# A change to a kernel

A Trainium2 kernel in Tile for eight cores. Each change is traced through the code before it is run; then its result is given, and at the end why.

## The inputs

From the reference program:

~~~python
kernel_name = 'mk_rec_standalone_d1_rec_40f637'
_drawn_inputs = setup_float32
def setup_float32(seed: int = 0):
    np.random.seed(seed)
    _w = jnp.asarray
    def _rec_inputs():
        import jax
        import jax.numpy as jnp
        _rk = jax.random.key(0)
        r_x = 7.22013e-05 + 1.00017 * jax.random.normal(jax.random.fold_in(_rk, 1), (4096, 512), jnp.float32)
        return r_x
    r_x = _rec_inputs()
    def _L0_rec_setup():
        import jax, jax.numpy as jnp
        import numpy as np
        IN, H1, H2, H3, H4, OUT = (512, 2048, 2048, 1024, 512, 1)
        key = jax.random.key(0)
        ks = jax.random.split(key, 12)
        def lin(k, fan_in, fan_out):
            bound = 1.0 / np.sqrt(fan_in)
            k1, k2 = jax.random.split(k)
            W = jax.random.uniform(k1, (fan_out, fan_in), jnp.float32, -bound, bound)
            b = jax.random.uniform(k2, (fan_out,), jnp.float32, -bound, bound)
            return (W, b)
        x = jax.random.normal(ks[0], (16384, IN), jnp.float32)
        cross_w = jnp.ones((IN,), jnp.float32)
        cross_b = jnp.zeros((IN,), jnp.float32)
        W1, b1 = lin(ks[1], IN, H1)
        W2, b2 = lin(ks[2], H1, H2)
        W3, b3 = lin(ks[3], H2, H3)
        W4, b4 = lin(ks[4], H3, H4)
        Wo, bo = lin(ks[5], H4, OUT)
        return {'x': x, 'cross_w': cross_w, 'cross_b': cross_b, 'W1': W1, 'b1': b1, 'W2': W2, 'b2': b2, 'W3': W3, 'b3': b3, 'W4': W4, 'b4': b4, 'Wo': Wo, 'bo': bo}
    _L0_rec_all = _L0_rec_setup()
    _L0_rec_in = {k: v for k, v in _L0_rec_all.items() if k in ('cross_w', 'cross_b', 'W1', 'b1', 'W2', 'b2', 'W3', 'b3', 'W4', 'b4', 'Wo', 'bo', )}
    del _L0_rec_all
    return {
        "r_x": r_x,
        "L0_rec_cross_w": _L0_rec_in["cross_w"],
        "L0_rec_cross_b": _L0_rec_in["cross_b"],
        "L0_rec_W1": _L0_rec_in["W1"],
        "L0_rec_b1": _L0_rec_in["b1"],
        "L0_rec_W2": _L0_rec_in["W2"],
        "L0_rec_b2": _L0_rec_in["b2"],
        "L0_rec_W3": _L0_rec_in["W3"],
        "L0_rec_b3": _L0_rec_in["b3"],
        "L0_rec_W4": _L0_rec_in["W4"],
        "L0_rec_b4": _L0_rec_in["b4"],
        "L0_rec_Wo": _L0_rec_in["Wo"],
        "L0_rec_bo": _L0_rec_in["bo"],
    }
def setup_float32(seed=0):
    import zlib
    import numpy as np
    out = dict(_drawn_inputs(seed))
    spreads = {'L0_rec_cross_w': (1.0, 0.2), 'L0_rec_cross_b': (0.0, 0.8)}
    factors = {'L0_rec_b1': 27.041, 'L0_rec_b2': 8.0, 'L0_rec_b3': 8.0, 'L0_rec_b4': 4.327}
    for name, (base, spread) in spreads.items():
        noise = np.random.default_rng([zlib.crc32(name.encode()), seed]).standard_normal(out[name].shape)
        drawn = base * np.exp(spread * noise) if base else spread * noise
        out[name] = jnp.asarray(drawn.astype(out[name].dtype))
    for name, factor in factors.items():
        out[name] = (out[name] * factor).astype(out[name].dtype)
    return out
def setup_inputs():
    return {k: jnp.asarray(v).astype(jnp.bfloat16) for k, v in setup_float32(0).items()}
~~~

## The kernel

This version passes the check below.

~~~python
from concourse import mybir
BF = mybir.dt.bfloat16
F32 = mybir.dt.float32
ACT = mybir.ActivationFunctionType
ALU = mybir.AluOpType
ET = mybir.EngineType
P = 128
T = 512
H = 256
def input_shard_spec():
    return {"r_x": (("core_a", "core_b", "hbm"), None)}
def kernel(tc, ins, outs):
    nc = tc.nc
    out = outs[0]
    x = ins["r_x"]
    W1, W2, W3, W4 = [ins["L0_rec_W%d" % i] for i in (1, 2, 3, 4)]
    with (
        tc.sbuf_pool(name="const", bufs=1) as cp,
        tc.sbuf_pool(name="raw", bufs=6) as rp,
        tc.sbuf_pool(name="sums", bufs=2) as sp,
        tc.sbuf_pool(name="first", bufs=4) as gp,
        tc.sbuf_pool(name="left", bufs=1) as lp,
        tc.sbuf_pool(name="right", bufs=2) as ip,
        tc.sbuf_pool(name="small", bufs=1) as qp,
        tc.sbuf_pool(name="tmp", bufs=2) as tp,
        tc.sbuf_pool(name="scl", bufs=4) as hp,
        tc.psum_pool(name="ps", bufs=8) as pp,
        tc.manual_schedule(),
    ):
        def bank(dtype=F32, n=T, p=P):
            return pp.tile([p, n], dtype, name="ps", tag="ps")
        def four(t, o, n):
            return t[:, o : o + 4 * n].rearrange("p (k n) -> p k n", k=4)
        xh = ip.tile([P, 8 * T], BF, name="right12", tag="right12")
        xT = [four(xh, s * 4 * H, H) for s in (0, 1)]
        w1 = []
        wlow = rp.tile([P, 8 * T], BF, name="wlow", tag="raw")
        whigh = rp.tile([P, 8 * T], BF, name="whigh", tag="raw")
        def load_w1(r, n):
            t = four(whigh, 4 * (r - 1024), n) if n == T else four(wlow, 4 * r, n)
            nc.sync.dma_start_transpose(out=t, in_=W1[r : r + n, :])
            for m in range(n // P):
                w1.append(t[:, :, m * P : (m + 1) * P])
        nc.sync.dma_start_transpose(out=xT[0][:], in_=x[0:H, :])
        load_w1(0, 256)
        nc.sync.dma_start_transpose(out=xT[1][:], in_=x[H:T, :])
        load_w1(256, 256)
        load_w1(512, 256)
        load_w1(768, 256)
        load_w1(1024, 512)
        load_w1(1536, 512)
        raws = []
        for Wl, pairs in ((W2, 8), (W3, 4)):
            for i in range(pairs):
                t = rp.tile([P, 16, 2 * P], BF, name="raw", tag="raw")
                nc.sync.dma_start_transpose(out=t[:], in_=Wl[i * 256 : (i + 1) * 256, :])
                raws.append(t)
        w4 = rp.tile([P, 8, T], BF, name="w4", tag="raw")
        nc.sync.dma_start_transpose(out=w4[:], in_=W4[:, :])
        crow = cp.tile([8, P], BF, name="crow")
        nc.gpsimd.dma_start(out=crow[0:4, :], in_=ins["L0_rec_cross_w"][:].rearrange("(k p) -> k p", p=P))
        nc.gpsimd.dma_start(out=crow[4:8, :], in_=ins["L0_rec_cross_b"][:].rearrange("(k p) -> k p", p=P))
        ident = cp.tile([64, 64], BF, name="ident")
        nc.gpsimd.memset(ident[:], 1.0)
        nc.gpsimd.affine_select(
            out=ident[:], in_=ident[:], compare_op=ALU.is_equal, fill=0.0, base=0,
            pattern=[[-1, 64]], channel_multiplier=1,
        )
        prow = cp.tile([64, P], BF, name="prow")
        off = {}
        r = 0
        for n in ("b1", "b2", "b3", "b4", "Wo"):
            v = ins["L0_rec_" + n]
            src = v[:, :].flatten() if n == "Wo" else v[:]
            k = src.shape[0] // P
            nc.gpsimd.dma_start(out=prow[r : r + k, :], in_=src.rearrange("(k p) -> k p", p=P))
            off[n] = r
            r += k
        npar = r
        bo = cp.tile([1, 1], BF, name="bo")
        nc.gpsimd.dma_start(out=bo[:], in_=ins["L0_rec_bo"][:].unsqueeze(1))
        z = cp.tile([P, T], BF, name="z")
        nc.vector.memset(z[:], 0.0)
        warm = bank()
        for _ in range(6):
            nc.tensor.matmul(warm[:], lhsT=z[:, 0:P], rhs=z[:], start=True, stop=True)
        zf = cp.tile([P, 1], F32, name="zf")
        nc.scalar.activation(zf[:], z[:, 0:1], ACT.Relu)
        cps = bank(BF, 8)
        nc.tensor.transpose(cps[:], crow[:], ident[0:8, 0:8])
        cwb = cp.tile([P, 8], BF, name="cwb")
        nc.vector.tensor_copy(cwb[:], cps[:])
        cbb = cwb[:, 4:8]
        nc.tensor.matmul(warm[:, 0:H], lhsT=z[:, 0:P], rhs=z[:, 0:H], start=True, stop=True)
        cbf = cp.tile([P, 4], F32, name="cbf")
        nc.vector.tensor_copy(cbf[:], cps[:, 4:8])
        xl = ip.tile([P, 8 * T // 2], F32, name="right12", tag="right12")
        xw1 = xl[:, 0:T].rearrange("p (s t) -> p s t", s=2)
        l1t = xl[:, T : 3 * T]
        h0 = [four(xh, (2 + s) * 4 * H, H) for s in (0, 1)]
        def cross(s):
            xw = bank()
            for k in range(4):
                nc.tensor.matmul(xw[:, 0:H], lhsT=cwb[:, k : k + 1].to_broadcast([P, P]), rhs=xT[s][:, k, :], start=k == 0, stop=k == 3)
            return xw
        def widen(s, xw):
            nc.scalar.activation(xw1[:, s, :], xw[:, 0:H], ACT.Identity, bias=1.0)
        def scale(s, ks):
            for k in ks:
                t = hp.tile([P, H], F32, name="h0t", tag="h0t")
                nc.vector.tensor_tensor(out=t[:], in0=xw1[:, s, :], in1=xT[s][:, k, :], op=ALU.mult)
                if k:
                    nc.scalar.activation(h0[s][:, k, :], t[:], ACT.Identity, bias=cbf[:, k : k + 1])
                else:
                    nc.gpsimd.tensor_scalar(
                        out=h0[s][:, k, :], in0=t[:], scalar1=cbf[:, k : k + 1], scalar2=None, op0=ALU.add
                    )
        par = cp.tile([P, 64], F32, name="par")
        parb = cp.tile([P, 64], BF, name="parb")
        def params():
            pt = bank(BF, 64)
            nc.tensor.transpose(pt[:, :npar], prow[:npar, :], ident[:npar, :npar])
            nc.vector.tensor_copy(par[:, :npar], pt[:, :npar])
            return pt
        c1 = cp.tile([P, 2], F32, name="c1")
        def l1(j, s, rhs):
            ps = bank()
            for m in (0, 1):
                for k in range(4):
                    nc.tensor.matmul(
                        ps[:, m * H : (m + 1) * H], lhsT=w1[2 * j + m][:, k, :], rhs=rhs[s][:, k, :],
                        start=m == k == 0, stop=k == 3, skip_group_check=True,
                    )
            return ps
        def l1_bias():
            ps = bank(n=2)
            for m in (0, 1):
                for k in range(4):
                    nc.tensor.matmul(
                        ps[:, m : m + 1], lhsT=w1[m][:, k, :], rhs=cbb[:, k : k + 1], start=k == 0, stop=k == 3,
                        skip_group_check=True,
                    )
            return ps
        def l1_unscaled(ps, s):
            t = l1t[:, s * T : (s + 1) * T].rearrange("p (m t) -> p m t", m=2)
            nc.vector.tensor_tensor(
                out=t, in0=ps[:].rearrange("p (m t) -> p m t", m=2),
                in1=xw1[:, s : s + 1, :].to_broadcast([P, 2, H]), op=ALU.mult,
            )
            return t
        def half(h, m, c):
            return h[:, m // 2, 2 * c + m % 2, :]
        def l1_evac(src, j, s, bias):
            for m in (0, 1):
                nc.scalar.activation(
                    half(h1, 2 * j + m, s), src[:, m * H : (m + 1) * H], ACT.Relu,
                    bias=bias[:, m : m + 1],
                )
        def l1_b(j):
            b = off["b1"] + 2 * j
            return par[:, b : b + 2]
        FORMS = (
            (0, 0, 1, 1, ALU.add), (1, 0, 0, 0, ALU.subtract), (0, 0, 0, 1, ALU.add), (1, 0, 1, 1, ALU.add),
            (0, 1, 1, 1, ALU.subtract),
        )
        class Right:
            def __init__(self, h, d):
                self.h, self.d = h, d
                self.in12 = None
                self.one = {}
            def t13(self, j):
                nc.vector.tensor_tensor(
                    out=self.d[:, j, 0:2, :], in0=self.h[:, j, 2:4, :], in1=self.h[:, j, 0:3:2, :], op=ALU.subtract
                )
            def t2(self, j):
                nc.vector.tensor_tensor(
                    out=self.d[:, j, 2, :], in0=self.h[:, j, 3, :], in1=self.d[:, j, 0, :], op=ALU.subtract
                )
            def t4(self, j):
                nc.vector.tensor_tensor(
                    out=self.d[:, j, 3, :], in0=self.h[:, j, 1, :], in1=self.d[:, j, 2, :], op=ALU.subtract
                )
            def tops(self, j):
                return [(512, lambda: self.t13(j)), (256, lambda: self.t2(j)), (256, lambda: self.t4(j))]
            def tsum(self, j):
                for n, fn in self.tops(j):
                    fn()
            def ops12(self, k0, k1, lo, hi, eng):
                if self.in12 is None:
                    self.in12 = ip.tile([P, 8 * T], BF, name="right12", tag="right12")[:].rearrange(
                        "p (x k n t) -> p x k n t", x=2, k=4, n=4
                    )
                if k1 > k0 + 1:
                    o = self.in12[:, lo, k0:k1]
                    h = self.h[:, 2 * k0 : 2 * k1, lo, :].rearrange("p (k r) (c t) -> p k r c t", r=2, c=2)
                else:
                    o = self.in12[:, lo:hi, k0]
                    h = self.h[:, 2 * k0 : 2 * k1, lo:hi, :].rearrange("p r x (c t) -> p x r c t", c=2)
                return self.four(o, h, eng)
            def ops(self, x, k0, k1, eng):
                if x not in self.one:
                    n = "right%d" % x
                    self.one[x] = (ip if x == 5 else lp).tile([P, 4 * T], BF, name=n, tag=n)[:].rearrange("p (k n t) -> p k n t", k=4, n=4)
                d = self.d[:, 2 * k0 : 2 * k1, {5: 0, 4: 3}[x], :].rearrange("p (k r) (c t) -> p k r c t", r=2, c=2)
                return self.four(self.one[x][:, k0:k1], d, eng)
            def inner12(self, *a):
                for n, fn in self.ops12(*a):
                    fn()
            def four(self, o, b, eng):
                n = o.shape[1] * P
                sub = lambda o, x, y: lambda: eng.tensor_tensor(out=o, in0=x, in1=y, op=ALU.subtract)
                return [
                    (2 * n, sub(o[:, :, 0:2, :], b[:, :, :, 1, :], b[:, :, 0, :, :])),
                    (n, sub(o[:, :, 2, :], b[:, :, 1, 1, :], o[:, :, 0, :])),
                    (n, sub(o[:, :, 3, :], b[:, :, 1, 0, :], o[:, :, 2, :])),
                ]
        h1 = cp.tile([P, 8, 4, H], BF, name="h1")
        da, db = [cp.tile([P, 8, 4, H], BF, name=n) for n in ("da", "db")]
        R1 = Right(h1, da)
        class WSums:
            def __init__(self, t):
                self.t, self.n = t, t.shape[1] // 2
                self.s = {}
                self.a = [[t[:, c::2, r * P : (r + 1) * P] for c in (0, 1)] for r in (0, 1)]
            def sum(self, n, eng):
                pool = gp if n == 1 else sp
                self.s[n] = pool.tile([P, 8, P], BF, name="s%d" % n, tag="s%d" % n)
                a, s = self.a, self.get
                i0, i1, op = {
                    1: lambda: (a[1][0], a[1][1], ALU.add), 2: lambda: (s(1), a[0][0], ALU.subtract),
                    3: lambda: (a[0][0], a[1][0], ALU.subtract), 4: lambda: (a[0][1], s(2), ALU.subtract),
                }[n]()
                eng.tensor_tensor(out=s(n), in0=i0, in1=i1, op=op)
            def get(self, n):
                return self.s[n][:, : self.n, :]
        class Left:
            def __init__(self, wa, wb, kind, tag=None, place=None):
                self.w, self.kind = (wa, wb), kind
                self.x = x = 2 if kind == 12 else 1
                tag = tag or "left%d" % kind
                if place is None:
                    place = (ip if tag == "left5" else lp).tile([P, 4 * x * T], BF, name=tag, tag=tag)[:]
                self.s = place.rearrange(
                    "p (n k x m) -> p n k x m", n=4, k=4, x=x
                )
            def a(self, i, r):
                w = self.w[i]
                if self.kind == 5:
                    return w.get(1)[:, r::2, :].unsqueeze(2)
                m, lo = {4: (P, 1), 2: (0, 1)}.get(self.kind, (0, 0))
                t = w.t[:, :, m : m + P].rearrange("p (k r x) m -> p r k x m", r=2, x=2)
                return t[:, r, :, lo : lo + self.x, :]
            def sum(self, n, eng):
                s, a = self.s, self.a
                i0, i1, op = {
                    1: lambda: (a(1, 0), a(1, 1), ALU.add), 2: lambda: (s[:, 0], a(0, 0), ALU.subtract),
                    3: lambda: (a(0, 0), a(1, 0), ALU.subtract), 4: lambda: (a(0, 1), s[:, 1], ALU.subtract),
                }[n]()
                eng.tensor_tensor(out=s[:, n - 1], in0=i0, in1=i1, op=op)
        COL, STEP, HOP = 0.000512, 0.068, 0.1
        def cost(n):
            return STEP + n * 0.00052
        class Flow:
            def __init__(self, ve):
                self.pe, self.ve, self.ae = 0.0, ve, 0.0
                self.jobs, self.outs, self.n, self.free, self.spare, self.direct = [], [], 0, True, 0.2, False
            def job(self, key, n, fn, at=0.0, prio=0):
                self.chain(key, [(n, fn)], at, prio)
            def chain(self, key, ops, at=0.0, prio=0, n=None, after=()):
                if n is None:
                    self.n += 1
                    n = self.n
                self.jobs.append((prio, n, key, cost(ops[0][0]), at, ops, after))
                self.jobs.sort(key=lambda j: j[:2])
            def run(self, j):
                self.jobs.remove(j)
                prio, n, key, c, at, ops, after = j
                self.need(*after)
                ops[0][1]()
                self.ve = max(self.ve, at) + c
                if ops[1:]:
                    self.chain(key, ops[1:], self.ve + 0.13, prio, n)
            def need(self, *keys):
                while True:
                    todo = [j for j in self.jobs if j[2] in keys]
                    if not todo:
                        return
                    self.run(min(todo, key=lambda j: (j[4] > self.ve, j[0], j[1])))
            def fill(self, upto):
                while self.jobs:
                    ready = [j for j in self.jobs if j[4] <= self.ve and not any(i[2] in j[6] for i in self.jobs)]
                    if not ready:
                        at = min(j[4] for j in self.jobs if j[4] > self.ve)
                        if at >= upto:
                            return
                        self.ve = at
                        continue
                    if self.ve + ready[0][3] > upto + 0.05 * len(self.jobs) - 0.15:
                        return
                    self.run(ready[0])
            def vec(self, r, n, out, in0, in1, op=ALU.add):
                if not self.direct:
                    self.fill(r)
                nc.vector.tensor_tensor(out=out, in0=in0, in1=in1, op=op)
                self.ve = max(self.ve, r) + cost(n)
            def copy(self, o, i, r=None):
                r = max(r or 0.0, self.pe) + HOP
                if self.free:
                    self.flush(r)
                nc.scalar.copy(o, i)
                n = i.shape[-1]
                self.ae = max(self.ae, r) + 0.05 + n * 0.00083
                return self.ae + HOP
            def out(self, r, fn, then, late):
                self.outs.append((r, fn, then, late))
                self.outs.sort(key=lambda o: o[0])
            def emit(self, o):
                self.outs.remove(o)
                t, fn, then, late = o
                fn()
                self.ae = max(self.ae, t) + 0.37
                then(self.ae + HOP)
            def flush(self, r):
                while self.outs and max(self.ae, self.outs[0][0]) + 0.37 <= r - self.spare:
                    self.emit(self.outs[0])
            def flush_ready(self):
                while self.outs and self.outs[0][0] <= self.pe:
                    self.emit(self.outs[0])
            def flush_late(self):
                for o in [o for o in self.outs if o[3]]:
                    self.emit(o)
            def flush_all(self, late=True):
                for o in [o for o in self.outs if late or not o[3]]:
                    self.emit(o)
        F = Flow(0.0)
        def f32t(name):
            return tp.tile([P, H], F32, name=name, tag=name)
        def small(name):
            return qp.tile([P, P], F32, name=name, tag=name)
        def matmuls(ps, lhs, rhs, ks, n, start):
            for k in ks:
                nc.tensor.matmul(
                    ps, lhsT=lhs(k), rhs=rhs(k), start=start and k == 0, stop=k == n - 1, skip_group_check=True
                )
                F.pe += rhs(k).shape[-1] * COL
        def inner(x, X, L, R, i):
            al, ar, bl, br = [X[p][:, q * P : (q + 1) * P] for p in "ab" for q in (0, 1)]
            lone = x in (2, 4)
            S = lambda n: lambda k: L.s[:, n - 1, k, i, :]
            A = lambda p, r: lambda k: L.a(p, r)[:, k, i, :]
            src = R.d[:, :, 0, :] if x == 5 else R.d[:, :, 3, :] if x == 4 else R.h[:, :, x - 1, :]
            B = lambda r, c: lambda k: src[:, 2 * k + r, c * P : (c + 1) * P]
            D = lambda n: lambda k: (R.one[x] if x > 2 else R.in12[:, x - 1])[:, k, {1: 0, 3: 1, 2: 2, 4: 3}[n], :]
            f, u2 = [small("%s%d" % (n, x)) for n in ("f", "w")]
            mul = lambda ps, lhs, rhs, start=False: matmuls(ps, lhs, rhs, range(4), 4, start)
            pu = qp.tile([P, H if lone else P], F32, name="u%d" % x, tag="u%d" % x)
            u1 = pu[:, P:H] if lone else pu[:]
            mul(bl, A(0, 0), B(0, 0), lone)
            F.copy(pu[:, 0:P] if lone else al, bl)
            yield
            mul(ar, S(1), D(1))
            F.copy(f[:], ar)
            yield
            mul(bl, S(2), D(2))
            F.copy(u1, bl)
            yield
            mul(al, A(0, 1), B(1, 0))
            yield
            if not lone:
                mul(ar, S(4), B(1, 1))
                F.vec(F.pe + HOP, P, ar, u1, ar)
                yield
            mul(bl, S(3), D(3))
            t = F.copy(u2[:], bl)
            yield
            if lone:
                mul(ar, S(4), B(1, 1))
                yield
            mul(bl, A(1, 1), D(4))
            if lone:
                F.vec(F.pe + HOP, H, X["a"], pu[:], X["a"])
            F.vec(max(t, F.pe + HOP), P, br, u2[:], f[:])
            yield
        class Pair:
            def __init__(self, key, ws, R, hn, i, b0, X):
                self.key, self.ws, self.R, self.hn, self.i, self.X = key, ws, R, hn, i, X
                self.lo, self.hi = 2 * i, 2 * i + 1
                self.bl, self.bh = [par[:, b0 + m : b0 + m + 1] for m in (self.lo, self.hi)]
                self.t = {}
                self.at = {}
                self.start2 = True
                self.place = {}
            def mul(self, m, ps, start, ks=None):
                ws, h, d, t = self.ws, self.R.h, self.R.d, self.ws.t
                s = {3: 4, 5: 1, 6: 2, 7: 3}.get(m)
                F.need((self.key, s))
                lhs = {
                    1: lambda k: t[:, 2 * k, 0:P], 2: lambda k: t[:, 2 * k + 1, 0:P],
                    4: lambda k: t[:, 2 * k + 1, P : 2 * P],
                }.get(m, lambda k: ws.get(s)[:, k, :])
                rhs = {
                    1: lambda k: h[:, k, 0, :], 2: lambda k: h[:, k, 1, :], 3: lambda k: h[:, k, 3, :],
                    4: lambda k: d[:, k, 3, :], 5: lambda k: d[:, k, 0, :], 6: lambda k: d[:, k, 2, :],
                    7: lambda k: d[:, k, 1, :],
                }[m]
                matmuls(ps, lhs, rhs, ks or range(ws.n), ws.n, start)
            def out(self, r, c, src, t):
                def fn():
                    nc.scalar.activation(
                        self.place.get((r, c), half(self.hn, self.hi if r else self.lo, c)), src, ACT.Relu,
                        bias=self.bh if r else self.bl,
                    )
                F.out(t, fn, lambda t: self.done(r, c, t), (r, c) == (1, 0))
            def done(self, r, c, t):
                pass
            def hold(self, n):
                self.t[n] = f32t("c%d" % n)
                self.at[n] = F.copy(self.t[n][:], self.X[1 if n > 5 else n], None)
            def add(self, r, c, n, src, t):
                y = hp.tile([P, H], F32, name="y", tag="h0t")
                F.vec(max(t, self.at[n]), H, y[:], self.t[n][:], src)
                self.out(r, c, y[:], F.ve + HOP + 0.3)
            def step(self, m, part=None):
                n = self.ws.n
                ks = {None: range(n), 0: range(n // 2), 1: range(n // 2, n)}[part]
                X = self.X[{1: 1, 5: 5, 2: 2, 6: 1, 3: 5, 7: 1, 4: 1}[m]]
                self.mul(m, X, m in (1, 5) or m == 2 and self.start2, ks)
                if part == 0:
                    return
                if m in (6, 7):
                    self.hold(m)
                if m == 3:
                    self.add(0, 1, 6, X, F.pe + HOP)
                if m == 7:
                    self.add(1, 1, 7, self.t[5][:], 0.0)
                if m == 4:
                    self.out(1, 0, X, F.pe + HOP)
        x0w = cross(0)
        widen(0, x0w)
        p00 = l1(0, 0, xT)
        x1w = cross(1)
        p01 = l1(0, 1, xT)
        scale(0, (0, 1))
        widen(1, x1w)
        scale(0, (2, 3))
        scale(1, (0,))
        pt = params()
        scale(1, (1, 2, 3))
        pb1 = l1_bias()
        b = off["b1"]
        nc.vector.tensor_tensor(out=c1[:], in0=pb1[:], in1=par[:, b : b + 2], op=ALU.add)
        nc.vector.tensor_copy(parb[:, :npar], pt[:, :npar])
        J = 3
        h2 = cp.tile([P, 8, 4, H], BF, name="h2")
        scratch = h2[:].rearrange("p j n t -> p (j n) t")
        lsum = scratch[:, 10:15, :].rearrange("p n (k m) -> p n k m", k=2)
        rsum = scratch[:, 0:10, :].rearrange("p (a k) t -> p a k t", k=2)
        la = [[w1[2 * J + r][:, c::2, :] for c in (0, 1)] for r in (0, 1)]
        for n in (3, 2, 0, 4, 1):
            f = FORMS[n]
            nc.gpsimd.tensor_tensor(out=lsum[:, n], in0=la[f[0]][f[1]], in1=la[f[2]][f[3]], op=f[4])
        def l1_rsums():
            for o, s0, k0, s1, k1, op in ((0, 0, 0, 1, 1, ALU.add), (1, 0, 1, 0, 0, ALU.subtract), (2, 1, 0, 1, 1, ALU.subtract)):
                nc.vector.tensor_tensor(out=rsum[:, o], in0=h0[s0][:, k0::2, :], in1=h0[s1][:, k1::2, :], op=op)
            nc.vector.tensor_tensor(
                out=scratch[:, 6:10, :], in0=h0[0][:], in1=h0[1][:], op=ALU.add
            )
        def l1_mul(n, ps, start):
            lhs, rhs = {
                1: (lsum[:, 0], rsum[:, 0]), 2: (lsum[:, 3], h0[0][:, 0::2, :]), 3: (la[0][0], rsum[:, 2]),
                4: (la[1][1], rsum[:, 1]), 5: (lsum[:, 2], h0[1][:, 1::2, :]),
                6: (lsum[:, 1], [rsum[:, 3, 0, :], rsum[:, 4, 0, :]]), 7: (lsum[:, 4], [rsum[:, 3, 1, :], rsum[:, 4, 1, :]]),
            }[n]
            for k in (0, 1):
                nc.tensor.matmul(
                    ps[:, 0:H], lhsT=lhs[:, k, :], rhs=rhs[k] if n > 5 else rhs[:, k, :],
                    start=start and k == 0, stop=k == 1, skip_group_check=True,
                )
        def l1_out(r, c, src):
            m = 2 * J + r
            b = off["b1"] + m
            nc.scalar.activation(half(h1, m, c), src, ACT.Relu, bias=par[:, b : b + 1])
        r0 = l1_unscaled(p00, 0)
        r1 = l1_unscaled(p01, 1)
        l1_evac(l1(1, 0, h0), 1, 0, l1_b(1))
        l1_evac(r0.rearrange("p m t -> p (m t)"), 0, 0, c1)
        l1_evac(l1(2, 0, h0), 2, 0, l1_b(2))
        l1_evac(r1.rearrange("p m t -> p (m t)"), 0, 1, c1)
        l1_rsums()
        e1, e2 = l1(1, 1, h0), l1(2, 1, h0)
        pb, pa, pc = bank(), bank(), bank()
        c, q, v = [hp.tile([P, H], F32, name=n, tag="h0t")[:] for n in ("lc", "lq", "lv")]
        l1_mul(2, pb, True)
        l1_mul(5, pa, True)
        l1_mul(1, pc, True)
        nc.scalar.copy(c, pb[:, 0:H])
        nc.vector.tensor_tensor(out=q, in0=c, in1=pa[:, 0:H], op=ALU.add)
        nc.vector.tensor_tensor(out=v, in0=pc[:, 0:H], in1=q, op=ALU.subtract)
        l1_evac(e1, 1, 1, l1_b(1))
        l1_evac(e2, 2, 1, l1_b(2))
        e = l1(4, 0, h0)
        l1_mul(4, pb, False)
        l1_mul(3, pa, False)
        l1_out(1, 0, pb[:, 0:H])
        l1_out(0, 1, pa[:, 0:H])
        l1_evac(e, 4, 0, l1_b(4))
        R1.tsum(0)
        R1.tsum(1)
        l1_evac(l1(4, 1, h0), 4, 1, l1_b(4))
        l1_mul(7, pb, False)
        l1_mul(6, pa, False)
        for r, ps in ((0, pb), (1, pa)):
            u = hp.tile([P, H], F32, name="lu", tag="h0t")
            nc.vector.tensor_tensor(out=u[:], in0=v, in1=ps[:, 0:H], op=ALU.add)
            l1_out(r, r, u[:])
        R1.tsum(2)
        R1.tsum(4)
        R1.tsum(3)
        W = [WSums(r) for r in raws] + [WSums(w4[:, :, 0 : 2 * P])]
        first, second = Left(W[0], W[1], 1, "left5"), Left(W[0], W[1], 2, "right4")
        R1.inner12(0, 1, 0, 1, nc.gpsimd)
        R1.inner12(1, 2, 0, 1, nc.gpsimd)
        BANKS = {4: "1a 5a 1b 2a 5b 4a", 5: "1a 1b 5a 5b 4a 2a"}
        def banks(g):
            x = {}
            for n in BANKS.get(g, "1a 5a 5b 2a 1b").split():
                b = bank()
                m, p = int(n[0]), n[1]
                x.setdefault(m, {})[p] = b[:, 0:H]
                if m in (2, 4):
                    x[m]["b"] = b[:, H:T]
            return x
        def clear(n, p):
            q = P * (p == "a")
            F.copy(nx[n][p][:, q : q + P], z[:, 0:P])
        for j in range(5, 7):
            for c in (0, 1):
                l1_evac(l1(j, c, h0), j, c, l1_b(j))
            if j == 5:
                R1.tsum(j)
                R1.inner12(2, 3, 0, 1, nc.gpsimd)
            W[j - 5].sum(1, nc.vector)
        e = [l1(7, c, h0) for c in (0, 1)]
        nx = banks(0)
        clear(1, "b")
        clear(1, "a")
        for c in (0, 1):
            l1_evac(e[c], 7, c, l1_b(7))
        R1.inner12(3, 4, 0, 1, nc.vector)
        for fn in (R1.t13, R1.t2, R1.t4):
            fn(6)
            fn(7)
        for s, order in ((first, (1, 2, 4, 3)), (second, (1, 2, 3, 4))):
            for n in order:
                s.sum(n, nc.gpsimd)
        R2, R3 = Right(h2, db), Right(h1[:, 0:4], da)
        def wsum(w, n, prio=0, at=0.0):
            if w < 13:
                F.job((w, n), 1024 if w < 12 else 512, lambda: W[w].sum(n, nc.vector), max(at, F.pe), prio)
        wsum(0, 2)
        wsum(0, 4)
        F.ve = 2.0
        F.chain(("i2", 0), R1.ops12(0, 4, 1, 2, nc.vector), 3.75)
        for w, n in ((1, 2), (1, 4), (0, 3), (1, 3), (2, 1), (3, 1)):
            wsum(w, n, 0, 3.9 if w < 2 else 3.0 * w - 1.4)
        F.chain(("i5", 0), R1.ops(5, 0, 4, nc.vector), 3.9, 1)
        PLAIN = "6a0 11a c1b c5b 6a1 3a 11b 6b 7a 3b "
        HEAD = "1 5 2 1 5 2 1 5 2 1 5 2 1 5 2 1 5 2 c1a c5a 1 5 2 "
        ORDER = {
            0: "1 2 5a0 5b0 1 5a1 1 1 1 c5a 5b1 c1a 3a0 c5b 1 6a0 1 6a1 2 c1b 3a1 2 6b0 2 6b1 2 3b0 2 3b1 2 11a 11b 7a 7b 4a r 4b",
            3: HEAD + PLAIN + "f 7b f 4a f 4b0",
            4: "1 5 4B 1 1 5 1 5 1 5 5 2 1 5 2 c1a c5a 1 5 2 6a0 c1b c5b 2 6a1 2 3a0 2 3a1 2 11a 4 6b0 4 11b 6b1 4 3b0 4 "
            "3b1 4 7a0 4 7a1 4 7b 21a 21b",
        }
        ORDER[5] = HEAD + "4 6a0 11a c1b c5b 4 6a1 11b 4 6b0 4 6b1 4 3a0 4 3a1 4 3b f 7a 21a f 7b f 21b"
        USUAL = HEAD + PLAIN + "7b 4a r 4b"
        lfour = rp.tile([P, 8 * T], BF, name="lfour", tag="raw")
        L = pair = None
        for g in range(6):
            R, Rn, base, bn = (R1, R2, 0, "b2") if g < 4 else (R2, R3, 8, "b3")
            ws = 2 * g, 2 * g + 1
            X = nx
            before = pair
            pair = {
                p: Pair(w, W[w], R, Rn.h, w - base, off[bn], {n: X[n][p] for n in X}) for p, w in zip("ab", ws)
            }
            pair["b"].start2 = False
            def rights(Rn=Rn, pair=pair, last=g in (3, 5), deep=g < 4):
                seen, done = {"a": set(), "b": set()}, set()
                k = pair["a"].i // 2
                js = {p: pair[p].i for p in pair}
                pr = -1 if last else 1
                def once(key, has, t, ops, after=()):
                    if key not in done and has:
                        done.add(key)
                        F.chain(key, ops(), t, pr, after=after)
                def all_seen(*blocks):
                    return all(seen[p].issuperset(blocks) for p in "ab")
                def got(p, r, c, t):
                    seen[p].add((r, c))
                    j = js[p]
                    trio, every = seen[p].issuperset([(0, 0), (0, 1), (1, 1)]), len(seen[p]) == 4
                    once(("t", j), trio, t, lambda: Rn.tops(j)[:2])
                    once(("t4", j), every, t, lambda: Rn.tops(j)[2:], (("t", j),))
                    if not deep:
                        return
                    ts, t4s = [tuple((n, j) for j in js.values()) for n in ("t", "t4")]
                    if last:
                        for x in (1, 2):
                            once(("i%d" % x, 1, k), all_seen((x - 1, 0)), t, lambda: Rn.ops12(k, k + 1, x - 1, x, nc.vector))
                    else:
                        once(("i12", 1, k), all_seen((0, 0), (1, 0)), t, lambda: Rn.ops12(k, k + 1, 0, 2, nc.vector))
                    once(("i4", 1, k), done.issuperset(t4s), t, lambda: Rn.ops(4, k, k + 1, nc.vector), t4s)
                    once(("i5", 1, k), done.issuperset(ts), t, lambda: Rn.ops(5, k, k + 1, nc.vector), ts)
                for p in pair:
                    pair[p].done = lambda r, c, t, p=p: got(p, r, c, t)
            rights()
            if g == 0:
                chain = {1: inner(1, X[1], first, R, 0), 2: inner(2, X[2], second, R, 0)}
            else:
                chain = {x: inner(x, X[x], L[n], R, i) for x, n, i in ((1, 12, 0), (2, 12, 1), (5, 5, 0), (4, 4, 0)) if x in X}
            if g == 1:
                F.need(("i5", 0))
            if g == 4:
                F.flush_all(False)
                F.need(
                    *[(n, 1, k) for n in ("i1", "i12", "i5") for k in range(4)], *[("t", j) for j in range(8)]
                )
            if g < 5:
                a, b = W[2 * g + 2], W[2 * g + 3]
                N = {n: Left(a, b, n) for n in (12, 5)}
                if g > 2:
                    N[4] = Left(a, b, 4, None, lfour[:, 4 * (g - 3) * T : 4 * (g - 2) * T])
            def lefts(n, ks):
                for k in ks:
                    N[n].sum(k, nc.gpsimd)
            def left_jobs(n, ks, at):
                s = N[n]
                F.chain(("l", n, g + 1), [(512 * s.x, lambda k=k: s.sum(k, nc.vector)) for k in ks], at)
            if 0 < g < 5:
                F.need((2 * g + 2, 1), (2 * g + 3, 1))
                lefts(5, (1, 2, 4, 3))
            if g == 0:
                lefts(12, (1, 2, 4, 3))
                left_jobs(5, (1, 2, 4, 3), 7.5)
            if g == 1:
                F.need((2, 1), (3, 1))
            F.need(("l", 5, g))
            for w in (2 * g + 4, 2 * g + 5):
                wsum(w, 1, 0, F.pe + (4.0, 10.5 if g == 2 else 8.0)[w % 2] if g else (11.2, 15.2)[w % 2])
            turns = {n: 0 for n in range(8)}
            for o in ORDER.get(g, USUAL).split():
                if o == "r":
                    F.flush_late()
                elif o == "f":
                    F.flush_ready()
                elif len(o) == 1:
                    n = int(o)
                    if g == 0 and n == 2 and turns[n] == 1:
                        F.need(("i2", 0))
                    if g == 4 and n == 2 and not turns[n]:
                        F.flush_all()
                        F.need(
                            *[("i2", 1, k) for k in range(4)]
                        )
                    if n == 4 and not turns[4]:
                        F.need(*[("t4", j) for j in range(8)], *[("i4", 1, k) for k in range(4)], ("l", 4, g))
                    next(chain[n])
                    turns[n] += 1
                elif o == "4B":
                    before["b"].step(4, 1)
                    F.chain(("l", 4, 4), [(512, lambda k=k, s=L[4]: s.sum(k, nc.vector)) for k in (1, 2, 4, 3)], F.pe)
                elif o[0] == "c":
                    pair[o[2]].hold(int(o[1]))
                elif o[:2] in ("11", "21"):
                    q = pair[o[2]]
                    if o[0] == "1":
                        q.add(0, 0, 1, q.X[2], F.pe + HOP)
                    else:
                        q.add(1, 0, 7, q.X[4], F.pe + HOP)
                else:
                    m, q = int(o[0]), pair[o[1]]
                    F.spare = 0.2 if (g, o) != (2, "7b") else 0.45
                    F.direct = (g, o) == (3, "7b")
                    q.step(m, int(o[2]) if len(o) > 2 else None)
                    F.spare, F.direct = 0.2, False
                    if o == {0: "3b1", 4: "3a1"}.get(g, "6b") and g < 5:
                        nx = banks(g + 1)
                        slots = BANKS.get(g + 1, "1a 5a 5b 2a 1b").split()
                        todo = [(int(s[0]), s[1]) for s in slots if s[0] in "15"]
                        soon = [(int(s[0]), s[1]) for s in slots[: 2 if g == 4 else 3] if s[0] in "15"]
                    if g < 5:
                        when = {"6b": 2, "7a": 2, "3b1": 2} if g < 4 else {"3b0": 1, "7a0": 1, "7a1": 4}
                        for _ in range(when.get(o, 0)):
                            if todo and (todo[0] in soon or o[0] == "7"):
                                clear(*todo.pop(0))
                    s = {6: 2, 3: 4, 7: 3}.get(m)
                    if s and not o[2:] == "0":
                        wsum(q.key + 2, s, 0, F.pe + 5.0 * (g == 3 and o in ("3b", "7a", "7b")))
            if 0 < g < 5:
                lefts(12, (1, 2, 4, 3))
            if g == 4:
                lefts(4, (1, 2, 4, 3))
            L = N
        F.flush_all()
        F.fill(1e9)
        h3 = R3.h
        def relu(o, i, m, eng):
            b = par[:, off["b4"] + m : off["b4"] + m + 1]
            if eng == 0:
                nc.scalar.activation(o, i, ACT.Relu, bias=b)
            else:
                nc.vector.tensor_scalar(out=o, in0=i, scalar1=b, scalar2=0.0, op0=ALU.add, op1=ALU.max)
        wo = off["Wo"]
        one = cp.tile([P, P], BF, name="one")
        nc.gpsimd.memset(one[:], 0.0)
        nc.gpsimd.memset(one[:, 0:1], 1.0)
        h21 = qp.tile([P, H], BF, name="f2", tag="f2")
        def column(t, m):
            nc.gpsimd.memset(t[:], 0.0)
            nc.gpsimd.tensor_copy(t[:, 0:1], parb[:, wo + m : wo + m + 1])
            return t
        wo3 = column(cp.tile([P, P], BF, name="wo3"), 3)
        wo1 = column(qp.tile([P, P], BF, name="w2", tag="w2"), 1)
        bof = cp.tile([1, 1], F32, name="bof")
        nc.gpsimd.tensor_copy(bof[:], bo[:])
        r4 = ip.tile([P, 2 * T], F32, name="right5", tag="right5")[:].rearrange("p (j n t) -> p j n t", j=1, n=4)
        rz = lp.tile([P, 4 * T], F32, name="left12", tag="left12")
        r42 = rz[:, 0 : 2 * T]
        zt = rz[:, 2 * T : 4 * T]
        zz = [[zt[:, (2 * j + i) * H : (2 * j + i + 1) * H] for i in (0, 1)] for j in (0, 1)]
        z4 = qp.tile([P, T], BF, name="u4", tag="u4")
        l4 = bank()
        def block2(ks):
            for k in ks:
                nc.tensor.matmul(
                    l4[:], lhsT=w4[:, k, 2 * P : 3 * P], rhs=h3[:, k // 2, k % 2 :: 2, :], start=k == 0, stop=k == 7
                )
        block2((0, 1, 2, 3, 4, 6))
        def early():
            relu(r42[:, 0:T], l4[:], 2, 0)
            for c in (0, 1):
                nc.vector.tensor_scalar(
                    out=zz[0][c], in0=r42[:, c * H : (c + 1) * H], scalar1=par[:, wo + 2 : wo + 3],
                    scalar2=None, op0=ALU.mult,
                )
        seen = [0, 0]
        def weigh(m, c):
            n = seen[c]
            seen[c] += 1
            last = n or not c
            nc.vector.scalar_tensor_tensor(
                out=z4[:, c * H : (c + 1) * H] if last else zz[1][c], in0=half(r4, m, c),
                scalar=par[:, wo + m : wo + m + 1], in1=zz[n][c], op0=ALU.mult, op1=ALU.add,
            )
        Q = H // 2
        pieces = [slice(0, H), slice(H, H + Q), slice(H + Q, T)]
        h4 = [cp.tile([P, sl.stop - sl.start], BF, name="h4_%d" % i) for i, sl in enumerate(pieces)]
        def block3(i):
            sl = pieces[i]
            n = sl.stop - sl.start
            ps = bank()
            lo = sl.start % H
            for k in range(8):
                nc.tensor.matmul(
                    ps[:, 0:n], lhsT=w4[:, k, 3 * P : 4 * P], rhs=half(h3, k, sl.start // H)[:, lo : lo + n], start=k == 0, stop=k == 7
                )
            relu(h4[i][:], ps[:, 0:n], 3, i == 2)
        X = {n: bank()[:, 0:H] for n in (1, 5, 2)}
        q = Pair(12, W[12], R3, r4, 0, off["b4"], X)
        q.place[1, 0] = h21[:]
        F.free = False
        q.step(1)
        q.hold(1)
        q.step(2)
        q.add(0, 0, 1, X[2], 0.0)
        block2((5, 7))
        q.step(5)
        q.hold(5)
        early()
        q.step(6)
        F.flush_all()
        block3(1)
        q.step(3)
        weigh(0, 0)
        q.step(7)
        F.flush_all()
        weigh(0, 1)
        block3(0)
        weigh(1, 1)
        q.step(4)
        F.flush_all()
        block3(2)
        py = [bank() for _ in pieces]
        def out_z(i, first):
            sl = pieces[i]
            nc.tensor.matmul(
                py[i][:, 0 : sl.stop - sl.start], lhsT=one[:], rhs=z4[:, sl], start=first, stop=not first
            )
        def out_h(i, first):
            n = pieces[i].stop - pieces[i].start
            nc.tensor.matmul(py[i][:, 0:n], lhsT=wo3[:], rhs=h4[i][:], start=first, stop=not first)
        out_h(1, True)
        out_z(1, False)
        out_h(0, True)
        nc.tensor.matmul(py[0][:, 0:H], lhsT=one[:], rhs=z4[:, 0:H], start=False, stop=False)
        nc.tensor.matmul(py[0][:, 0:H], lhsT=wo1[:], rhs=h21[:], start=False, stop=True)
        out_z(2, True)
        out_h(2, False)
        mine = cp.tile([1, T], BF, name="mine")
        for i in (1, 0, 2):
            sl = pieces[i]
            n = sl.stop - sl.start
            if i == 0:
                nc.scalar.activation(mine[:, sl], py[i][0:1, 0:n], ACT.Identity, bias=bof[:])
            else:
                nc.vector.tensor_scalar(out=mine[:, sl], in0=py[i][0:1, 0:n], scalar1=bof[:], scalar2=None, op0=ALU.add)
        every = cp.tile([1, 8, T], BF, name="every")
        with tc.collective(replica_groups=[list(range(8))], shared_outs=[every[:]], sems=1) as cc:
            (recv,) = cc.sems
            inc = cc.remote_dma_broadcast_einops(every[:], mine[:], remote_sem=recv, repeat="R p f -> S p R f")
            cc.wait_inc(recv, inc, acquire=[every[:]])
        nc.sync.dma_start(out=out[:, :].flatten().rearrange("(o t) -> o t", o=1), in_=every[:].rearrange("p r f -> p (r f)"))
~~~

## The check

Each version is built for the chip and then run in the instruction-level simulator with its race detector on. The run must end, and the outputs must be finite and agree with the reference within bounds. A version can fail by a data race, a semaphore race, a deadlock, NaN or inf, wrong values, a read of memory that it has not written, or a refusal by the build. The simulator fills memory that was never written with NaN and refuses most reads of bytes that still belong to an earlier tile. Tile gives a tile its slot at its first write; tiles of one tag take their slots in the order in which the code first writes them, while other ready work may be reordered; a deadlock over slots is found when the kernel is built. The race detector takes semaphore waits and drains, with what follows from them, as order. Queue order serves between TensorE's matmuls and transposes, except in the row-tile case below; on another engine it does not order a compute instruction's write after an earlier compute instruction's read, whatever the distance. It also counts as data races, when nothing orders them, two engines on one PSUM bank and 32-partition quadrant, reads included; two matmuls from different row tiles of one tiling mode into one bank and quadrant; and two Pool instructions in which different Q7 cores both read or both write the same 16 partitions, the cores being counted from each operand's start partition. A wait on an engine's compute instruction covers its earlier compute instructions. Most reads of SBUF or PSUM bytes last written under another tensor's name are refused, padding included.

## Change 1, to the kernel above

~~~diff
--- before.py
+++ after.py
@@ -201,7 +201,7 @@
                 if x not in self.one:
                     n = "right%d" % x
                     self.one[x] = (ip if x == 5 else lp).tile([P, 4 * T], BF, name=n, tag=n)[:].rearrange("p (k n t) -> p k n t", k=4, n=4)
-                d = self.d[:, 2 * k0 : 2 * k1, {5: 0, 4: 3}[x], :].rearrange("p (k r) (c t) -> p k r c t", r=2, c=2)
+                d = (self.h if x == 3 else self.d)[:, 2 * k0 : 2 * k1, {5: 0, 4: 3, 3: 3}[x], :].rearrange("p (k r) (c t) -> p k r c t", r=2, c=2)
                 return self.four(self.one[x][:, k0:k1], d, eng)
             def inner12(self, *a):
                 for n, fn in self.ops12(*a):
@@ -245,8 +245,8 @@
                 )
             def a(self, i, r):
                 w = self.w[i]
-                if self.kind == 5:
-                    return w.get(1)[:, r::2, :].unsqueeze(2)
+                if self.kind in (3, 5):
+                    return w.get({3: 4, 5: 1}[self.kind])[:, r::2, :].unsqueeze(2)
                 m, lo = {4: (P, 1), 2: (0, 1)}.get(self.kind, (0, 0))
                 t = w.t[:, :, m : m + P].rearrange("p (k r x) m -> p r k x m", r=2, x=2)
                 return t[:, r, :, lo : lo + self.x, :]
@@ -345,15 +345,16 @@
                 F.pe += rhs(k).shape[-1] * COL
         def inner(x, X, L, R, i):
             al, ar, bl, br = [X[p][:, q * P : (q + 1) * P] for p in "ab" for q in (0, 1)]
-            lone = x in (2, 4)
+            lone = x in (2, 3, 4)
             S = lambda n: lambda k: L.s[:, n - 1, k, i, :]
             A = lambda p, r: lambda k: L.a(p, r)[:, k, i, :]
-            src = R.d[:, :, 0, :] if x == 5 else R.d[:, :, 3, :] if x == 4 else R.h[:, :, x - 1, :]
+            src = R.d[:, :, 0, :] if x == 5 else R.d[:, :, 3, :] if x == 4 else R.h[:, :, 3 if x == 3 else x - 1, :]
             B = lambda r, c: lambda k: src[:, 2 * k + r, c * P : (c + 1) * P]
             D = lambda n: lambda k: (R.one[x] if x > 2 else R.in12[:, x - 1])[:, k, {1: 0, 3: 1, 2: 2, 4: 3}[n], :]
-            f, u2 = [small("%s%d" % (n, x)) for n in ("f", "w")]
+            own = 4 if x == 3 else x
+            f, u2 = [small("%s%d" % (n, own)) for n in ("f", "w")]
             mul = lambda ps, lhs, rhs, start=False: matmuls(ps, lhs, rhs, range(4), 4, start)
-            pu = qp.tile([P, H if lone else P], F32, name="u%d" % x, tag="u%d" % x)
+            pu = qp.tile([P, H if lone else P], F32, name="u%d" % own, tag="u%d" % own)
             u1 = pu[:, P:H] if lone else pu[:]
             mul(bl, A(0, 0), B(0, 0), lone)
             F.copy(pu[:, 0:P] if lone else al, bl)
@@ -420,6 +421,11 @@
                 y = hp.tile([P, H], F32, name="y", tag="h0t")
                 F.vec(max(t, self.at[n]), H, y[:], self.t[n][:], src)
                 self.out(r, c, y[:], F.ve + HOP + 0.3)
+            def add12(self):
+                y = hp.tile([P, H], F32, name="y", tag="h0t")
+                F.vec(self.at[6], H, y[:], self.t[6][:], self.X[5])
+                F.vec(F.pe + HOP, H, y[:], y[:], self.X[3])
+                self.out(0, 1, y[:], F.ve + HOP + 0.3)
             def step(self, m, part=None):
                 n = self.ws.n
                 ks = {None: range(n), 0: range(n // 2), 1: range(n // 2, n)}[part]
@@ -520,14 +526,14 @@
         first, second = Left(W[0], W[1], 1, "left5"), Left(W[0], W[1], 2, "right4")
         R1.inner12(0, 1, 0, 1, nc.gpsimd)
         R1.inner12(1, 2, 0, 1, nc.gpsimd)
-        BANKS = {4: "1a 5a 1b 2a 5b 4a", 5: "1a 1b 5a 5b 4a 2a"}
+        BANKS = {4: "1a 5a 1b 2a 5b 4a", 5: "1a 1b 5a 5b 4a 2a 3a"}
         def banks(g):
             x = {}
             for n in BANKS.get(g, "1a 5a 5b 2a 1b").split():
                 b = bank()
                 m, p = int(n[0]), n[1]
                 x.setdefault(m, {})[p] = b[:, 0:H]
-                if m in (2, 4):
+                if m in (2, 3, 4):
                     x[m]["b"] = b[:, H:T]
             return x
         def clear(n, p):
@@ -572,7 +578,10 @@
             4: "1 5 4B 1 1 5 1 5 1 5 5 2 1 5 2 c1a c5a 1 5 2 6a0 c1b c5b 2 6a1 2 3a0 2 3a1 2 11a 4 6b0 4 11b 6b1 4 3b0 4 "
             "3b1 4 7a0 4 7a1 4 7b 21a 21b",
         }
-        ORDER[5] = HEAD + "4 6a0 11a c1b c5b 4 6a1 11b 4 6b0 4 6b1 4 3a0 4 3a1 4 3b f 7a 21a f 7b f 21b"
+        ORDER[5] = (
+            "1 5 2 1 5 2 1 5 2 3 1 5 2 3 1 5 2 3 1 5 2 3 c1a c5a 4 1 5 2 3 6a0 4 11a c1b c5b 3 6a1 4 11b 3 6b0 4 12a "
+            "6b1 4 12b 7a0 4 7a1 4 21a f 7b f 21b"
+        )
         USUAL = HEAD + PLAIN + "7b 4a r 4b"
         lfour = rp.tile([P, 8 * T], BF, name="lfour", tag="raw")
         L = pair = None
@@ -618,7 +627,7 @@
             if g == 0:
                 chain = {1: inner(1, X[1], first, R, 0), 2: inner(2, X[2], second, R, 0)}
             else:
-                chain = {x: inner(x, X[x], L[n], R, i) for x, n, i in ((1, 12, 0), (2, 12, 1), (5, 5, 0), (4, 4, 0)) if x in X}
+                chain = {x: inner(x, X[x], L[n], R, i) for x, n, i in ((1, 12, 0), (2, 12, 1), (5, 5, 0), (4, 4, 0), (3, 3, 0)) if x in X}
             if g == 1:
                 F.need(("i5", 0))
             if g == 4:
@@ -630,6 +639,10 @@
                 a, b = W[2 * g + 2], W[2 * g + 3]
                 N = {n: Left(a, b, n) for n in (12, 5)}
                 if g > 2:
+                    if g == 4:
+                        more = ip.tile([P, 8 * T], BF, name="right12", tag="right12")
+                        R2.one[3] = more[:, 0 : 4 * T].rearrange("p (k n t) -> p k n t", k=4, n=4)
+                        N[3] = Left(a, b, 3, None, more[:, 4 * T : 8 * T])
                     N[4] = Left(a, b, 4, None, lfour[:, 4 * (g - 3) * T : 4 * (g - 2) * T])
             def lefts(n, ks):
                 for k in ks:
@@ -663,6 +676,9 @@
                         F.need(
                             *[("i2", 1, k) for k in range(4)]
                         )
+                        F.chain(("i3", 1), R2.ops(3, 0, 4, nc.vector), F.pe + 1.0)
+                    if n == 3 and not turns[3]:
+                        F.need((10, 4), (11, 4), ("i3", 1), ("l", 3, 5))
                     if n == 4 and not turns[4]:
                         F.need(*[("t4", j) for j in range(8)], *[("i4", 1, k) for k in range(4)], ("l", 4, g))
                     next(chain[n])
@@ -672,9 +688,12 @@
                     F.chain(("l", 4, 4), [(512, lambda k=k, s=L[4]: s.sum(k, nc.vector)) for k in (1, 2, 4, 3)], F.pe)
                 elif o[0] == "c":
                     pair[o[2]].hold(int(o[1]))
-                elif o[:2] in ("11", "21"):
+                elif o[:2] in ("11", "12", "21"):
                     q = pair[o[2]]
-                    if o[0] == "1":
+                    if o[1] == "2":
+                        q.add12()
+                        wsum(q.key + 2, 4)
+                    elif o[0] == "1":
                         q.add(0, 0, 1, q.X[2], F.pe + HOP)
                     else:
                         q.add(1, 0, 7, q.X[4], F.pe + HOP)
@@ -697,6 +716,11 @@
                     s = {6: 2, 3: 4, 7: 3}.get(m)
                     if s and not o[2:] == "0":
                         wsum(q.key + 2, s, 0, F.pe + 5.0 * (g == 3 and o in ("3b", "7a", "7b")))
+                    if (g, o) == (4, "3b1"):
+                        F.chain(
+                            ("l", 3, 5), [(512, lambda k=k, s=N[3]: s.sum(k, nc.vector)) for k in (1, 2, 3, 4)], F.pe, 0, None,
+                            ((10, 4), (11, 4)),
+                        )
             if 0 < g < 5:
                 lefts(12, (1, 2, 4, 3))
             if g == 4:
~~~

### Trace

1. The diff, in order.
 - `Right.ops`: x == 3 reads `self.h[..., 3, :]`.
 - `Left.a`: kind 3 reads `w.get(4)[:, r::2, :]`.
 - `inner`: x = 3 becomes lone. `own = 4 if x == 3 else x` names its scratch, so it uses the tags `f4`, `w4`, `u4` in pool `small` (bufs=1).
 - `Pair.add12`: a `y` tile of tag `h0t`, reading `t[6]`, X[5] and X[3].
 - `BANKS[5]` gains `3a`: one more PSUM bank, with `b` in its right half.
 - `ORDER[5]` is rewritten with seven `3` turns, 12a and 12b, and without the 3a/3b steps.
 - `chain` gains (3, 3, 0).
 - At g == 4, `more` (tag `right12`, bufs=2) holds `R2.one[3]` and `N[3]`.
 - Job `("i3", 1)` is added, a `need` before the first `3`, the `12` branch with `wsum(q.key + 2, 4)`, and job `("l", 3, 5)` after 3b1.

2. Does `more` get a slot? Tag `right12` is first written in the order xh, xl, R1.in12, R2.in12, more. With two slots, `more` takes the one of R1.in12, whose last reads are inner 1 and 2 of g = 3. Its own first write is job i3 or l3 in g = 4, later in the code. R3 makes no in12, because `deep` is false from g = 4. The slot closes, and no space is added.

3. Who writes the bytes of `more`? The first 4T columns come from `R2.ops(3, 0, 4, nc.vector)`, chained after `F.flush_all()` at the first `2` of g = 4, when every h2 block has been emitted. The last 4T come from the four `N[3]` sums, in the order 1, 2, 3, 4: sum 2 needs s1, sum 4 needs s2, so the order serves. They run after keys (10, 4) and (11, 4). The line `F.need((10, 4), (11, 4), ("i3", 1), ("l", 3, 5))` puts all of them ahead of the first matmul of inner 3. All operands are bf16 in SBUF on VectorE, which is legal.

4. The s4 tiles: `sums` has two buffers, holding W[10] and W[11]. The third, for W[12], is created by `wsum(q.key + 2, 4)` at 12a. Inner 3 reads W[10]'s s4 directly in turns 1 and 4 (`A(0, 0)`, `A(0, 1)`) and W[11]'s in turn 7. Token 12a follows the seventh `3`, so the reads precede the reuse. For 12b the key is 13, which `wsum` ignores.

5. PSUM: seven banks in g = 5 against eight buffers. Group 4 holds six, so two are free and five of its banks must be released. Group 4's banks are last read by holds and `add` calls that are emitted inside its own order; later outputs read SBUF `y` tiles. First writes of group 5's banks are the clears of 1a, 1b, 5a, 5b, then 2a, 3a, 4a. Nothing blocks there. Inside 3a, `mul(bl, ..., lone)` starts the bank once; per the Trainium skill's PSUM page, a matmul with the first flag clears the whole bank's bits in its quadrants, so the other three quarters are overwritten at their first matmul.

6. `add12`: `at[6]` and `t[6]` exist once 6a1 (or 6b1) has run `hold(6)`. The order has 6a1 before 12a and 6b1 before 12b. Each vector add has one PSUM input. This closes.

7. The scratch tags are next. Inner 3 yields these turns as a lone product:
 - turn 1 copies bl into `pu[:, 0:P]`;
 - turn 2 copies ar into `f`;
 - turn 3 copies bl into `u1`, that is `pu[:, P:H]`;
 - turn 4 is a matmul only;
 - turn 5 copies bl into `u2`;
 - turn 6 is a matmul only;
 - turn 7 has the last matmul, then vector adds reading `pu[:]`, and `u2[:]` with `f[:]`.
 The seven-turn life of `u4`, `f4` and `w4` under x = 3 therefore ends at turn 7.

8. The tokens of `ORDER[5]` with counters: `3(1) 1 5 2 3(2) 1 5 2 3(3) 1 5 2 3(4) c1a c5a 4(1) 1 5 2 3(5) 6a0 4(2) 11a c1b c5b 3(6) 6a1 4(3) 11b 3(7) 6b0 4(4)`, and on to `4(7)` after 7a1. So 4(1) falls between 3(4) and 3(5).

9. Question: do the two generators share storage at that point? A generator body runs from its first `next`, so 4(1) calls `small("f4")`, `small("w4")` and `qp.tile(..., tag="u4")` anew. Pool `small` is opened as `tc.sbuf_pool(name="small", bufs=1)`, so each tag has one slot. At 3(4), the u4 slot holds inner 3's `pu`, and the f4 slot its `f`; both have reads still to come in 3(7). At 4(1), `F.copy(pu[:, 0:P], bl)` is the first write of the second u4 tile, on ScalarE.

10. What would let that copy go? The release of inner 3's `pu`, which needs the VectorE add `F.vec(F.pe + HOP, H, X["a"], pu[:], X["a"])` of 3(7). That add follows 3(7)'s matmul into bl, which comes after the copy `F.copy(u2[:], bl)` of 3(5) has read bl, since they use the same bank columns. That copy is on ScalarE too, written after the copy of 4(1). The kernel runs under `tc.manual_schedule()`, so the written order stands, and the Trainium skill's PSUM page calls the ScalarE queue strict FIFO. The cycle is: copy of 4(1), add of 3(7), copy of 3(5), copy of 4(1).

11. Does the earlier use of `u4` have such an overlap? In g = 4 only x = 4 uses it, with its seven turns ending at the `4` after 7a1. In g = 5 before the change, only x = 4 as well, and `z4` takes `u4` after the loop. So the overlap is new. The f4 tag repeats it: 4(2) writes a new f4 before 3(7) reads the old one.

12. Weighing: the operands, weight sums, banks and `more` trace clean. The shared single-slot tags with interleaved lifetimes form a cycle in written order that no lucky timing can undo. Only a scheduler free to move the copy of 4(1) behind 3(7) would escape, which the manual schedule speaks against. The forecast is a slot deadlock, found when the kernel is built.

Verdict before the run: it deadlocks (chance of passing: 6 in 100).

### Result

The version deadlocked.

~~~text
concourse.bass_interp.DeadlockException: Deadlock detected!
Tile u4_1967 (needed by I-1972, InstTensorCopy from kernel.py::310) is waiting for a slot of tag 'u4' (without tag= or offset=, a tile's tag is its name) of pool 'small' (bufs=1); all of that tag's slots are held by u4_1896.
If the tiles on a line above must be live at the same time, raise bufs= for their tag or give some of them another tag.
Core 0, ins I-1999, InstActivation from kernel.py::410 deadlocked waiting for instruction I-1972, InstTensorCopy from kernel.py::310 to start in instruction I-1999
Core 0, ins I-2000, InstTensorCopy from kernel.py::310 deadlocked waiting for instruction I-1999, InstActivation from kernel.py::410 to start in instruction I-2000
Core 0, ins I-2005, InstMatmult from kernel.py::342 deadlocked waiting for instruction I-1972, InstTensorCopy from kernel.py::310 to complete in instruction I-2005
Core 0, ins I-2006, InstMatmult from kernel.py::342 deadlocked waiting for instruction I-1972, InstTensorCopy from kernel.py::310 to complete in instruction I-2006
Core 0, ins I-2006, InstMatmult from kernel.py::342 deadlocked waiting for instruction I-2005, InstMatmult from kernel.py::342 to start in instruction I-2006
Core 0, ins I-2007, InstMatmult from kernel.py::342 deadlocked waiting for instruction I-2006, InstMatmult from kernel.py::342 to start in instruction I-2007
Core 0, ins I-2009, InstActivation from kernel.py::410 deadlocked waiting for instruction I-
~~~

## Trying a fix

Steps 9 and 10 found it: I-1972 (line 310) is 4(1)'s scalar copy, wanting u4_1967 while u4_1896, inner 3's `pu`, holds the only slot. `own = 4` shares all three scratch tags; inner 3 needs separate storage, and a `raw` slot fits.

~~~diff
--- before.py
+++ after.py
@@ -352,8 +352,11 @@
             B = lambda r, c: lambda k: src[:, 2 * k + r, c * P : (c + 1) * P]
             D = lambda n: lambda k: (R.one[x] if x > 2 else R.in12[:, x - 1])[:, k, {1: 0, 3: 1, 2: 2, 4: 3}[n], :]
-            own = 4 if x == 3 else x
-            f, u2 = [small("%s%d" % (n, own)) for n in ("f", "w")]
+            if x == 3:
+                box = rp.tile([P, T], F32, name="own3", tag="raw")
+                pu, u2, f = box[:, 0:H], box[:, H : H + P], box[:, H + P : T]
+            else:
+                f, u2 = [small("%s%d" % (n, x)) for n in ("f", "w")]
+                pu = qp.tile([P, H if lone else P], F32, name="u%d" % x, tag="u%d" % x)
             mul = lambda ps, lhs, rhs, start=False: matmuls(ps, lhs, rhs, range(4), 4, start)
-            pu = qp.tile([P, H if lone else P], F32, name="u%d" % own, tag="u%d" % own)
             u1 = pu[:, P:H] if lone else pu[:]
             mul(bl, A(0, 0), B(0, 0), lone)
~~~

The new tile is first written at 3(1), when only W[10], W[11], `w4` and `lfour` of the six `raw` slots are live; the slots of W[8] and W[9] are free. The `u4`, `f4` and `w4` lifetimes no longer interleave. New tags would add 2048 bytes against a few hundred spare by count; this adds none. Remaining risks are a hidden wait over `h0t` tiles and the rounding of the deeper sums. Chance of passing: 79 in 100.

The patched version passed the check.

The run confirms that scratch apart from `u4`, `f4` and `w4` lets the version build and pass the race and value checks; the patched version was not run on a chip. The patch cures the fault and keeps the whole change, giving up only a free `raw` slot in group 5. The spare space named in the forecast was not tested. The forecast counts one tag too many: the lives on `w4` did not overlap before the patch, since the fifth turn of inner 4, the first to write its `u2`, comes after the seventh `3`. Only `u4` and `f4` needed separate storage. Moving the `4` turns behind the seventh `3` would also end the overlap, at the cost of the interleaving; it was not tried.

## Why change 1 failed

The rule comes from the code and the message: pool `small` has `bufs=1`, and a tag's slot passes on only after its holder's last read. Where the written order is kept, two generators therefore cannot share a scratch tag there if one first writes its tile before the other's last read of its own, and that read depends on this write or on work queued behind it; interleaved turns alone do no harm, as `w4` shows. Before the change only x = 4 used `u4`, `f4` and `w4` in groups 4 and 5, and its seven turns in one group ended before those of the next began.

On a chip. The build stops while the instructions are being ordered, so no program exists and nothing reaches a chip.

The trace in hindsight. Steps 8 to 10 decided it, and the result bears them out. The recount of `ORDER[5]` agrees: four `3` before `c1a`, then the first `4`, then `3` five, six and seven.

Step 5 is false in one clause: "the other three quarters are overwritten at their first matmul". For a lone product matmuls reach only `bl`, `ar` and `al`; `br` is written by VectorE from `u2[:]` and `f[:]`.

The overlap on tag `f4` in step 11 also follows from that order; the printed message does not reach it. The result settles step 12's doubt about a scheduler moving the copy.

To carry over. When a new generator borrows another's scratch tag in a one-slot pool, lay the interleaved turns out in written order and check that the first tile's last read comes before the second tile's first write.
